# A change to a kernel

A Trainium2 kernel in raw Bass. Each change is traced through the code before it is run; then its result is given, and at the end why.

## The inputs

The reference program's inputs, by name, type and shape:

~~~text
L0_attn_x: float32 [8, 256, 256]
L0_attn_Wq: float32 [256, 2048]
L0_attn_Wk: float32 [256, 512]
L0_attn_Wv: float32 [256, 512]
L0_attn_Wo: float32 [2048, 256]
L0_attn_gq: float32 [128]
L0_attn_gk: float32 [128]
L0_ffn_gate_w: float32 [8, 256]
L0_ffn_w1: float32 [8, 176, 256]
L0_ffn_w2: float32 [8, 256, 176]
L0_ffn_w3: float32 [8, 176, 256]
L0_ffn_sw1: float32 [176, 256]
L0_ffn_sw2: float32 [256, 176]
L0_ffn_sw3: float32 [176, 256]
L0_ffn_expert_bias: float32 [8]
L0_c: float32 [8, 256]
L0_wmod: float32 [256, 1536]
L1_attn_w_q: float32 [128, 256]
L1_attn_w_k: float32 [128, 256]
L1_attn_w_v: float32 [128, 256]
L1_attn_w_o: float32 [256, 128]
L1_attn_gate: float32 [1]
L1_attn_M: float32 [128, 128]
L1_attn_z: float32 [128]
L1_ffn_norm_w: float32 [256]
L1_ffn_gate_w: float32 [16, 256]
L1_ffn_gate_b: float32 [16]
L1_ffn_w1: float32 [16, 512, 256]
L1_ffn_b1: float32 [16, 512]
L1_ffn_w2: float32 [16, 256, 256]
L1_ffn_b2: float32 [16, 256]
L1_c: float32 [8, 256]
L1_wmod: float32 [256, 1536]
~~~

## The kernel

This version passes the check below. Parts that the changes do not touch are left out, as marked.

~~~python
import numpy as np
import concourse.bass as bass
from concourse import mybir
from contextlib import ExitStack
ALU = mybir.AluOpType
ACT = mybir.ActivationFunctionType
AXX = mybir.AxisListType.X
F32 = mybir.dt.float32
BF16 = mybir.dt.bfloat16
U32 = mybir.dt.uint32
I32 = mybir.dt.int32
NB, NT, NU = 8, 16, 128
EXPERTS, TOPK = (8, 16), (2, 4)
NBLK, REG, ROW = 79, 2048 + 128, 529
FIRST, PART = 24, 6
RINGS = 5, 11
POOLED = (0, 6, 7)
SIGNAL = {
    stage: name
    for name, stages in {
        "kv_on_pe": "k_mm v_mm k_t", "kv_on_dve": "k_var k_n k_out", "kv_on_act": "k_sq v_out",
        "rsqrt_on_pool": "ln_rs k_rs q_rs f_rs", "norm_on_dve": "ln_var ln_x",
        "mod_on_pe": "mod_mm modc_mm", "mod_on_dve": "silu mod_out mod_clamp mod_one modc_out",
        "route_on_pe": "f_t f_gate f_rank s_mm s_t", "route_on_act": "f_sq f_src f_ht f_hb f_gb f_sig f_exp s_tanh s_at",
        "route_on_dve": "f_var f_top f_hot f_gw f_sum f_macc f_w f_pos s_act s_x",
        "dense_on_pe": "d_mm d_t d_y", "dense_on_act": "d_tanh d_at", "dense_on_dve": "d_act",
        "gain_on_pool": "f_gain f_x",
        "set_on_act": "silu_t gate_t", "set_on_dve": "b1_one gate zrow ones_v", "set_on_pool": "zeros zrow_0",
        "count_on_pe": "n_mm n_pre n_sel", "count_on_dve": "n_blk n_tab n_bi",
        "block_on_pe": "x_t h_mm y_mm", "block_on_act": "w_in x_out e_tanh", "block_on_dve": "e_a e_b e_g e_act y_out",
        "b2_on_pe": "g_t g_mm", "b2_on_dve": "g_add",
        "lin_on_pe": "qk_mm vv_mm ls_mm num o1_t wo1", "lin_on_dve": "el_min el_out ls_mask den o1", "lin_on_act": "el_exp vv_out o1_out",
        "res_on_dve": "res",
# ... lines 34 to 36 left out
ENGINE = {
    stage: (engine, float(weight))
    for engine, stages in {
        "PE": "n_mm .25 n_pre .2 n_sel .95 x_t .25 h_mm 1.8 y_mm .95 g_t .25 g_mm .95 h_t .45 k_mm 1.72 v_mm 1.72 k_t .45 mod_mm 1.72 modc_mm 3.6 f_t .45 f_gate .9 f_rank .4 s_mm 1.2 s_t .22 d_mm .3 d_t .5 d_y 2.7 "
              "p_t .33 scores .78 q_mm 1.73 q_ss .9 pv .65 wo .87 qk_mm 1.73 vv_mm .87 ls_mm .65 num .56 o1_t .22 wo1 .87",
        "ACT": "w_in 1.95 x_out .38 e_tanh .43 g_out .4 h_mod 1.05 k_sq 1.6 v_out .6 f_ht .62 f_hb .62 f_sig .2 f_sq .9 f_src .9 f_gb .6 f_exp .7 s_tanh .3 s_at .38 d_tanh .32 d_at .95 "
# ... lines 43 to 54 stand in the diff
        self.eng, self.passed = eng, {}
    def wait_ge(self, sem, value):
        if self.passed.get(sem.name, 0) < value:
            self.passed[sem.name] = value
            self.eng.wait_ge(sem, value)
class Chain:
    def __init__(self, sem):
        self.sem, self.n = sem, 0
    def up(self):
        self.n += 1
        return 1
class Plan:
# ... lines 67 to 69 left out
        self.free, self.held = list(POOLED), {}
        self.end.update({("in", load): t for load, t in LANDED.items()})
    def add(self, stage, *key, slot=0, by=1, bank=None, first=False, last=False):
        k = (stage, *key)
        sem = SIGNAL.get(stage, stage), slot
        n = self.count[sem] = self.count.get(sem, 0) + by
# ... lines 76 to 83 left out
    def chain(self, late, steps):
        self.chains.append([late, steps, next(steps), 0.0])
    def begin(self, c):
        late, steps, ask, ready = c
# ... lines 88 to 107 left out
    def run(self, until=None):
        while self.chains and (until is None or until not in self.end):
            best = None
            for c in self.chains:
                t, bank = self.begin(c)
                late = c[2].get("late", c[0])
# ... lines 114 to 138 left out
                self.chains.remove(c)
def do(stage, *key, **how):
# ... lines 141 to 147 stand in the diff
    def to_h(l, b, *after):
        yield from norm(2 * l, b, *after)
        yield do("ln_x", 2 * l, b, after=[("h_t", l, b - 1)] * (b > 0) + [("res", 1, b - 1)] * (l == 1 and b > 0))
# ... lines 151 to 176 left out
    def start_h():
        yield from to_h(0, 0, ("in", "x0"))
        for t in range(2):
            p.chain(KV, keys(0, t))
# ... lines 181 to 194 stand in the diff
            yield do("mod_out", l, n, bank=bk, last=True, after=[("mod_store", 0)] * l)
        for i in range(2):
            yield do("mod_clamp", l, i)
        yield do("mod_one", l)
        yield do("mod_store", l, slot=l, by=16)
# ... lines 200 to 208 stand in the diff
            yield from mod_rows(1)
    def queries():
# ... lines 211 to 237 left out
    def ffn0(b):
        prev = b > 0
# ... lines 240 to 258 left out
    def shared(b, i):
        bk = yield do("s_mm", b, i, first=True, after=[("f_ht", 0, b), ("in", "sw")] + [("s_x", b - 1, i)] * (b > 0))
        yield do("s_tanh", b, i, bank=bk)
        yield do("s_act", b, i, bank=bk, last=True)
        bk = yield do("s_t", b, i, first=True)
        yield do("s_at", b, i, bank=bk, last=True)
# ... lines 265 to 272 stand in the diff
        for e in range(r, 8, 2):
            room = [("d_t", b, 0, e // 4)] if i else [("d_t", b - 1, 1, e // 4)] * (b > 0)
# ... lines 275 to 281 left out
    def lin_attn(b):
# ... lines 283 to 300 left out
        f0 = yield do("wo1", b, first=True, after=[("bc", 1, b)])
        yield do("res", 1, b, bank=f0, last=True)
        p.chain(LATE, ffn1(b))
# ... lines 304 to 310 stand in the diff
        yield do("f_var", b)
        yield do("f_rs", b)
        yield do("f_src", b, after=[("f_send", 1, b - 1, 1, 3), ("f_t", 1, b - 1), ("g_t", b - 1)] * prev)
        yield do("f_gb", b, aside=True)
# ... lines 315 to 323 left out
        if b in (PART - 1, NB - 1):
            p.chain(LATE, spread(b // (NB - 1)))
        yield do("f_w", 1, b)
        p.chain(LATE, offsets(b))
# ... lines 328 to 334 stand in the diff
        bk = yield do("g_mm", b, first=True)
        yield do("g_add", b, bank=bk, last=True)
        yield do("f_gain", b, after=[("f_send", 1, b, 1, 3)] * (b == NB - 1))
        if b + 2 < NB:
            yield do("bc", 1, b + 2, slot=4 + b % 2, by=16, aside=True, after=[("f_gb", b)])
        yield do("f_x", b)
        yield do("store", b, by=16)
# ... lines 342 to 356 stand in the diff
        after = [("n_bi", 0), ("res", 0, NB - 1), ("store", PART - 1), ("f_send", 1, PART - 1, 1, 3)] + [("y_out", n - RINGS[0])] * (n >= RINGS[0])
        yield do("xb", n, slot=n % RINGS[0], by=16, after=after)
        if n + 1 < FIRST:
            p.chain(FILL, block(n + 1))
        yield do("x_t", n, bank=1, first=True, late=0.0, after=[("x_out", n - 1)] * (n > 0))
# ... lines 362 to 368 left out
        yield do("y_mm", n, bank=4 + n % 2, first=True, after=[("w2x", n)] + [("y_mm", n - 1)] * (n > 0))
        yield do("y_out", n, bank=4 + n % 2, last=True, after=[("y_add", n - 3)] * (n >= 3))
        yield do("y_add", n, slot=n % 2, by=16, after=[("y_add", n - 2)] * (n >= 2))
    def clamp(n):
# ... lines 373 to 379 stand in the diff
    def load_block(n):
        p.add("xb", n, slot=RINGS[0] + (n - FIRST) % RINGS[1], by=16)
    p.chain(KV, start_h())
    p.chain(KV, start())
    p.chain(LATE, fill())
# ... lines 385 to 423 left out
def build(nc, I, out):
    with ExitStack() as ctx:
# ... lines 426 to 433 left out
        own = {e: ctx.enter_context(nc.semaphore(f"{e}_own")) for e in ("dve", "act")}
        def done(stage, *key):
            slot, n = plan.value[(stage, *key)]
            return sems[slot], n
        def mine(stage, *key):
            return sems[plan.value[(stage, *key)][0]]
        bank = [ctx.enter_context(nc.psum_tensor(f"bank{i}", [128, 512], F32)) for i in range(8)]
# ... lines 441 to 447 stand in the diff
        BC = sb("BC", [128, 6, 1024])
        SC = sb("SC", [128, 10392])
# ... lines 450 to 458 left out
        def sc(a, n):
            return SC[:, a:a + n]
# ... lines 461 to 477 left out
        xnA = pair(RB[:, 4480:4992])
        resA = pair(RB[:, 4992:5504])
# ... lines 480 to 486 stand in the diff
        XB = (X[:, 0:12, :].rearrange("p t n -> p (t n)")[:, 0:530 * RINGS[0]].rearrange("p (r n) -> p r n", r=RINGS[0]),
              RC[:, 0:530 * RINGS[1]].rearrange("p (r n) -> p r n", r=RINGS[1]))
        F0, LA, F1 = 0, 5108, 7798
        hhT2 = tuple(sc(a, 512).rearrange("p (t c n) -> p t c n", t=2, c=2) for a in (F0, F1))
        xn2 = tuple(pair(sc(a + 512, 512)) for a in (F0, F1))
# ... lines 492 to 497 left out
        dact = sc(F0 + 3360, 704).bitcast(BF16).rearrange("p (h e n) -> p h e n", h=2, e=4)
        dactT = SC[0:88, F0 + 4064:F0 + 5088].bitcast(BF16).rearrange("p (h e c n) -> p h e c n", h=2, e=4, c=2)
        nw_ = free[:, 0:400], sc(F1, 400)
        h1, s1T, xnL = pair(sc(LA, 512)), pair(sc(LA + 1024, 512)), pair(sc(LA + 2178, 512))
        e1 = sc(LA + 512, 512)
# ... lines 503 to 509 stand in the diff
        mask1 = sb("mask1", [128, 384], BF16)
        onesf = sb("onesf", [128, 1])
# ... lines 512 to 551 left out
        zi = sb("zi", [1, 16], I32)
        bi = sb("bi", [1, 2, 2, 80], I32)
        def route(l):
            E, K = EXPERTS[l], TOPK[l]
            w = rt[:, l, :]
            v = {"w": w, "lg": pair(w[:, 8:8 + 2 * E]), "v8": pair(w[:, 40:56]), "ixf": pair(w[:, 56:72]), "gk": pair(w[:, 96:104]),
                 "dst": pair(w[:, 104:104 + 2 * K]), "pr": pair(w[:, 112:112 + 2 * E]), "sc": pair(w[:, 72:88]),
                 "oh": w[:, 144:144 + 2 * K * E].rearrange("p (t k e) -> p t k e", t=2, k=K),
                 "tmp": w[:, 272:272 + 2 * K * E].rearrange("p (t k e) -> p t k e", t=2, k=K), "Mj": Mj,
                 "xn": xn2[l], "hh": hh2[l], "hhT": hhT2[l]}
# ... lines 562 to 568 stand in the diff
        def table(i, n):
            part = n >= FIRST
            return bi[0:1, part, i, n - FIRST * part:n - FIRST * part + 1]
        def psum(stage, *key):
            return bank[plan.at[(stage, *key)]]
# ... lines 574 to 577 left out
        def modulate(eng, on, l, b):
            v = route(l)
            on.wait_ge(*done("ln_x", 2 * l + 1, b))
            on.wait_ge(*done("bc", l, b))
            if b:
                on.wait_ge(*(done("f_t", 0, b - 1) if l == 0 else done("f_x", b - 1)))
            eng.tensor_tensor(v["hh"], v["xn"], row(l, b, 512), ALU.mult).then_inc(mine("f_mul", l, b), 1)
        def shift(eng, on, l, b):
            v = route(l)
            on.wait_ge(*done("f_mul", l, b))
            eng.tensor_tensor(v["hh"], v["hh"], row(l, b, 256), ALU.add).then_inc(mine("f_add", l, b), 1)
# ... lines 589 to 596 left out
        def _(sp):
            on = Once(sp)
            sp.dma_start(cT[:, :, :, :].rearrange("p l c n -> p (l c n)"), I["cT"]).then_inc(L["cT"], 16)
            sp.dma_start(wmod[0][:, :, 0:512], wm[0][:, :, 0:512]).then_inc(L["wmA"], 16)
            sp.dma_start(Wk, I["L0_attn_Wk"].rearrange("(c p) n -> p c n", c=2)).then_inc(L["wk"], 16)
            sp.dma_start(Wv, I["L0_attn_Wv"].rearrange("(c p) n -> p c n", c=2)).then_inc(L["wv"], 16)
            sp.dma_start(Wq, I["L0_attn_Wq"].rearrange("(c p) n -> p c n", c=2)).then_inc(L["wq"], 16)
            sp.dma_start(X[:, 2:4, :], x_v[:, 2:4, :]).then_inc(L["x1"], 16)
            sp.dma_start(Wo, I["L0_attn_Wo"].rearrange("(h p) n -> p h n", p=128)).then_inc(L["wo"], 16)
            on.wait_ge(L["wq"], 16)
            for i in (2, 3, 4):
                lo, hi = x_part[i]
                sp.dma_start(X[:, lo:hi, :], x_v[:, lo:hi, :]).then_inc(L[f"x{i}"], 16)
            sp.dma_start(wmod[0][:, :, 512:1536], wm[0][:, :, 512:1536]).then_inc(L["wmB"], 16)
            sp.dma_start(wmod[1], wm[1]).then_inc(L["wm1"], 16)
            sp.dma_start(wqkv, I["wqkv"].rearrange("(c p) n -> p c n", c=2)).then_inc(L["small1"], 16)
            sp.dma_start(wo1, I["wo1"]).then_inc(L["small1"], 16)
            sp.dma_start(sw13[:, :, :], I["sw13"].rearrange("(c p) n -> p c n", c=2)).then_inc(L["sw"], 16)
            sp.dma_start(sw2[:, :, :], I["sw2"].rearrange("(c p) n -> p c n", c=2)).then_inc(L["sw"], 16)
            sp.dma_start(gw0[:, :, :].rearrange("p c n -> p (c n)"), I["gw0"]).then_inc(L["sw"], 16)
            sp.dma_start(gw1[:, :, :].rearrange("p c n -> p (c n)"), I["gw1"]).then_inc(L["small1"], 16)
            sp.dma_start(gb1[:, :], I["L1_ffn_gate_b"].rearrange("(a n) -> a n", a=1).broadcast_to([128, 16])).then_inc(L["small1"], 16)
            sp.dma_start(nw[:, :], I["nw"]).then_inc(L["small1"], 16)
            sp.dma_start(b1[:, :, :].rearrange("p j e -> p (j e)"), I["b1"]).then_inc(L["bias"], 16)
            sp.dma_start(b2[:, :], I["L1_ffn_b2"]).then_inc(L["bias"], 16)
            sp.dma_start(Mz[:, 0:128], I["L1_attn_M"]).then_inc(L["small1"], 16)
            sp.dma_start(Mz[:, 128:129], I["L1_attn_z"].rearrange("(p a) -> p a", a=1)).then_inc(L["small1"], 16)
            sp.dma_start(gat[:, 0:1], I["L1_attn_gate"].rearrange("(a n) -> a n", a=1).broadcast_to([128, 1])).then_inc(L["small1"], 16)
            def mod_store(l):
                on.wait_ge(*done("mod_one", l))
                sp.dma_start(modD[l], mrow[:, :]).then_inc(mine("mod_store", l), 16)
            def bc(l, b):
# ... lines 629 to 656 stand in the diff
                    for sent in sent_first():
                        on.wait_ge(*sent)
                    on.wait_ge(*done("store", PART - 1))
                    on.wait_ge(*done("res", 0, NB - 1))
                    on.wait_ge(*done("wo", NU - 1))
                    if n >= RINGS[0]:
# ... lines 663 to 669 stand in the diff
                    if n >= FIRST + RINGS[1]:
                        on.wait_ge(*done("y_out", n - RINGS[1]))
                r = sp.value_load(table(1, n), min_val=0, max_val=16 * REG)
                sp.dma_start(rows(n)[:, 0:ROW], xsD[bass.ds(r, 128), :]).then_inc(mine("xb", n), 16)
            def w2x(n):
                on.wait_ge(*done("n_bi", n >= FIRST))
                on.wait_ge(*done("res", 0, NB - 1))
                on.wait_ge(*done("wo", NU - 1))
# ... lines 678 to 680 left out
                sp.dma_start(W2[:, n % 4, :, :].rearrange("p c n -> p (c n)"), I["w2b"][bass.ds(r, 1), :, :].rearrange("a p n -> p (a n)")).then_inc(mine("w2x", n), 16)
            def w12():
                on.wait_ge(*done("wo", NU - 1))
                on.wait_ge(*done("res", 0, NB - 1))
                for q in range(4):
                    sp.dma_start(W1[:, 4 * q:4 * q + 4, :, :].rearrange("p e c n -> p (e c n)"), I["w1"][:, 4096 * q:4096 * q + 4096]).then_inc(mine("w12"), 16)
            def store(b):
# ... lines 688 to 694 stand in the diff
            on.wait_ge(*done("store", NB - 1))
            on.wait_ge(*done("merge"))
        @block.tensor
        def _(pe):
            on = Once(pe)
            def clear(*stage):
                held = plan.turn[stage]
                if held is not None:
                    on.wait_ge(*done(*held))
            def h_t(l, b):
                ps, x = psum("h_t", l, b), (xnA, xnL)[l]
                on.wait_ge(*done("ln_x", 2 * l, b))
# ... lines 707 to 744 left out
            def modc_mm(l):
# ... lines 746 to 751 left out
                m.then_inc(mine("modc_mm", l), 1)
            def f_t(l, b):
                v = route(l)
                on.wait_ge(*done("f_add" if l == 0 else "f_src", *((l, b) if l == 0 else (b,))))
# ... lines 756 to 834 left out
            def scores(u):
# ... lines 836 to 845 left out
                pe.matmul(diagonal, identb, triadd.unsqueeze(1).broadcast_to([128, 2, 128]), start=False, stop=True, skip_group_check=True).then_inc(mine("scores", u), 1)
# ... lines 847 to 855 left out
            def q_ss(p):
                on.wait_ge(*done("q_sq", p))
# ... lines 858 to 870 left out
            def wo(u):
# ... lines 872 to 900 left out
            def h_mm(n):
# ... lines 902 to 985 left out
        def _(act):
# ... lines 987 to 989 left out
            def silu_t(l):
# ... lines 991 to 994 left out
            def tables():
# ... lines 996 to 1053 left out
            def gate_t():
                on.wait_ge(L["small1"], 128)
                act.activation(gat[:, 1:2], gat[:, 0:1], ACT.Tanh, scale=0.5).then_inc(mine("gate_t"), 1)
            def f_sq(b):
# ... lines 1058 to 1062 left out
            def f_src(b):
                v = route(1)
                on.wait_ge(*done("f_rs", b))
                if b:
                    on.wait_ge(*done("f_send", 1, b - 1, 1, 3))
# ... lines 1068 to 1072 left out
            def f_gb(b):
                on.wait_ge(*done("bc", 1, b))
                if b:
                    on.wait_ge(*done("f_send", 1, b - 1, 1, 3))
                act.activation(route(1)["src"][:, :, 273:529], row(1, b, 768), ACT.Copy, scale=0.5).then_inc(mine("f_gb", b), 1)
# ... lines 1078 to 1109 left out
            def f_sig(b):
                v = route(0)
                on.wait_ge(*done("f_gate", 0, b))
                act.activation(v["sc"], pair(psum("f_sig", b)[:, 0:16]), ACT.Tanh, scale=0.5).then_inc(mine("f_sig", b), 1)
# ... lines 1114 to 1125 left out
            def w_in(n):
                on.wait_ge(*done("n_bi", n >= FIRST))
                on.wait_ge(*done("w12"))
                on.wait_ge(L["small1"], 128)
                if n >= 2:
                    on.wait_ge(*done("h_mm", n - 2))
# ... lines 1132 to 1134 left out
                m.then_inc(mine("w_in", n), 1)
            def x_out(n):
                on.wait_ge(*done("x_t", n))
                if n >= 2:
                    on.wait_ge(*done("h_mm", n - 2))
# ... lines 1140 to 1153 left out
            def vv_out(b):
                on.wait_ge(*done("vv_mm", b))
                on.wait_ge(*done("ones_v"))
# ... lines 1157 to 1172 left out
        def _(dve):
            on, ch, ex = Once(dve), Chain(own["dve"]), {}
# ... lines 1175 to 1177 left out
            def silu(l):
                on.wait_ge(*done("silu_t", l))
# ... lines 1180 to 1182 left out
            def modc_out(l):
                on.wait_ge(*done("modc_mm", l))
                dve.tensor_copy(modT[:, l, 0:2, :], pair(psum("modc_out", l)[:, 0:16])).then_inc(ch.sem, ch.up())
                dve.tensor_scalar(modT[:, l, 2:4, :], pair(psum("modc_out", l)[:, 16:32]), 1.0, None, ALU.add).then_inc(mine("modc_out", l), 1)
            def mod_out(l, n):
                on.wait_ge(*done("mod_mm", l, n))
                if l == 1:
                    on.wait_ge(*done("mod_store", 0))
# ... lines 1191 to 1204 left out
            def ln_var(k, b):
# ... lines 1206 to 1208 left out
                elif k == 1:
                    on.wait_ge(*done("res", 0, b))
                elif k == 2:
                    on.wait_ge(*done("s_x", b, 1))
                else:
                    on.wait_ge(*done("res", 1, b))
# ... lines 1215 to 1221 left out
            def ln_x(k, b):
                j = 2 * b
                on.wait_ge(*done("ln_rs", k, b))
# ... lines 1225 to 1228 left out
                elif k == 2:
                    dst = xnL
                    on.wait_ge(*done("bc", 1, 0))
                    if b:
                        on.wait_ge(*done("h_t", 1, b - 1))
                        on.wait_ge(*done("res", 1, b - 1))
# ... lines 1235 to 1241 stand in the diff
                        on.wait_ge(*(done("f_mul", 0, b - 1) if k == 1 else done("f_sq", b - 1)))
                for t in range(2):
                    m = dve.tensor_scalar(dst[:, t, :], X[:, j + t, :], mv[:, j + t, 0:1], rs[:, j + t, 1:2], ALU.subtract, ALU.mult)
                m.then_inc(mine("ln_x", k, b), 1)
            def f_mul(l, b):
                if not (l == 0 and b < NB - 1):
                    modulate(dve, on, l, b)
            def f_add(l, b):
                if not (l == 0 and b < NB - 1):
                    shift(dve, on, l, b)
            def f_var(b):
                w = rt[:, 1, :]
                on.wait_ge(*done("f_sq", b))
                dve.tensor_scalar(w[:, 2:4], w[:, 0:2], 1.0 / 256, 1e-5, ALU.mult, ALU.add).then_inc(mine("f_var", b), 1)
            def f_top(l, b):
                v, E = route(l), EXPERTS[l]
                if l == 0:
                    on.wait_ge(*done("f_sig", b))
                    on.wait_ge(L["tables"], 112)
                    dve.tensor_scalar(v["sc"], v["sc"], 0.5, 0.5, ALU.mult, ALU.add).then_inc(ch.sem, ch.up())
                    on.wait_ge(ch.sem, ch.n)
                    dve.tensor_tensor(v["lg"], v["sc"], ebias[:, :].unsqueeze(1).broadcast_to([128, 2, E]), ALU.add).then_inc(ch.sem, ch.up())
                else:
                    on.wait_ge(*done("f_gate", l, b))
                    dve.tensor_tensor(v["lg"], pair(psum("f_top", l, b)[:, 0:2 * E]), gb1[:, :].unsqueeze(1).broadcast_to([128, 2, E]), ALU.add).then_inc(ch.sem, ch.up())
# ... lines 1267 to 1277 left out
            def f_hot(l, b):
# ... lines 1279 to 1282 left out
                on.wait_ge(L["tables"], 112)
                dve.tensor_tensor(v["oh"], iotaE[:, 0:E].unsqueeze(1).unsqueeze(1).broadcast_to([128, 2, K, E]),
                                  v["ixf"][:, :, 0:K].unsqueeze(3).broadcast_to([128, 2, K, E]), ALU.is_equal).then_inc(ch.sem, ch.up())
# ... lines 1286 to 1294 left out
            def f_gw(b):
# ... lines 1296 to 1300 left out
                dve.tensor_tensor(v["pr"], v["pr"], v["sc"], ALU.mult).then_inc(ch.sem, ch.up())
# ... lines 1302 to 1325 left out
            def f_w(l, b):
                v = route(l)
                on.wait_ge(*done("f_sum", l, b))
                dve.tensor_tensor(v["gk"], v["gk"], v["w"][:, 92:94].unsqueeze(2).broadcast_to([128, 2, 4]), ALU.mult).then_inc(ch.sem, ch.up())
# ... lines 1330 to 1333 left out
                dve.tensor_tensor(v["tmp"], v["oh"], v["gk"].unsqueeze(3).broadcast_to([128, 2, 4, 16]), ALU.mult).then_inc(ch.sem, ch.up())
                on.wait_ge(ch.sem, ch.n)
                dve.tensor_reduce(v["src"][:, :, 257:273], v["tmp"].rearrange("p t k e -> p t e k"), AXX, ALU.add).then_inc(mine("f_w", l, b), 1)
            def f_pos(l, b):
# ... lines 1338 to 1340 left out
                dve.tensor_tensor(v["pr"], pair(psum("f_pos", l, b)[:, 0:2 * E]), baseE[:, 0:E].unsqueeze(1).broadcast_to([128, 2, E]), ALU.add).then_inc(ch.sem, ch.up())
                on.wait_ge(ch.sem, ch.n)
                dve.tensor_tensor(v["tmp"], v["oh"], v["pr"].unsqueeze(2).broadcast_to([128, 2, K, E]), ALU.mult).then_inc(ch.sem, ch.up())
                on.wait_ge(ch.sem, ch.n)
                dve.tensor_reduce(v["dst"], v["tmp"], AXX, ALU.add).then_inc(ch.sem, ch.up())
                on.wait_ge(ch.sem, ch.n)
                if b:
                    on.wait_ge(*done("f_send", l, b - 1, 1, K - 1))
# ... lines 1349 to 1353 left out
                on.wait_ge(ch.sem, ch.n)
                dve.tensor_tensor(a[:, 0:176], a[:, 176:352], ps[:, 176:352], ALU.mult).then_inc(mine("s_act", b, i), 1)
# ... lines 1356 to 1362 stand in the diff
                on.wait_ge(*done("k_sq", b, t))
                dve.tensor_scalar(ss[:, t, 4:8], ss[:, t, 0:4], 1.0 / 128, 1e-6, ALU.mult, ALU.add).then_inc(mine("k_var", b, t), 1)
            def k_n(b, t):
                ps = psum("k_n", b, t)
                on.wait_ge(*done("k_rs", b, t))
# ... lines 1368 to 1372 left out
                dve.tensor_tensor(kn[:, t, :].rearrange("p (g n) -> p g n", g=4), ps[:, :].rearrange("p (g n) -> p g n", g=4),
                                  kr[:, t, 0:4].unsqueeze(2).broadcast_to([128, 4, 128]), ALU.mult).then_inc(mine("k_n", b, t), 1)
# ... lines 1375 to 1381 left out
            def b1_one():
                on.wait_ge(L["bias"], 32)
                dve.tensor_scalar(b1[:, 2:4, :], b1[:, 2:4, :], 1.0, None, ALU.add).then_inc(mine("b1_one"), 1)
# ... lines 1385 to 1389 left out
            def gate():
                on.wait_ge(*done("gate_t"))
                dve.tensor_scalar(gat[:, 2:3], gat[:, 1:2], 0.5, 0.5, ALU.mult, ALU.add).then_inc(ch.sem, ch.up())
                dve.tensor_scalar(gat[:, 3:4], gat[:, 1:2], -0.5, 0.5, ALU.mult, ALU.add).then_inc(mine("gate"), 1)
            def zrow():
                on.wait_ge(*done("zrow_0"))
                on.wait_ge(L["tables"], 112)
                dve.tensor_copy(zt[:, 256:257].bitcast(U32), tokid[:, 16:17]).then_inc(mine("zrow"), 1)
# ... lines 1398 to 1402 left out
            def q_var(p):
                on.wait_ge(*done("q_ss", p))
                if p >= 2:
                    on.wait_ge(*done("q_rs", p - 2))
                dve.tensor_scalar(qs[:, p % 2, 0:4], psum("q_var", p)[:, 0:4], 128e-6, None, ALU.add).then_inc(mine("q_var", p), 1)
            def s_max(u):
# ... lines 1409 to 1414 left out
                on.wait_ge(*done("q_rs", u // 2))
                dve.scalar_tensor_tensor(s[:, 2:4], s[:, 0:2], -1.0, rq, ALU.mult, ALU.mult).then_inc(mine("s_max", u), 1)
            def s_rec(u):
                s = sm[:, u % 4, :]
# ... lines 1419 to 1425 stand in the diff
                    on.wait_ge(*done("h_t", 1, b))
                for t in range(2):
                    j = 2 * b + t
                    dve.tensor_tensor(tmp[:, t, :], ps[:, t * 256:t * 256 + 256], g, ALU.mult).then_inc(ch.sem, ch.up())
# ... lines 1430 to 1433 left out
                m.then_inc(mine("res", l, b), 1)
            def n_blk(part):
                ps, w, E = psum("n_blk", part), nw_[part], 16
                on.wait_ge(*done("n_mm", part))
                if part:
                    on.wait_ge(*done("f_t", 1, NB - 1))
# ... lines 1440 to 1446 stand in the diff
                on.wait_ge(ch.sem, ch.n)
                dve.tensor_copy(w[0:E, 0:1], spi[0:E, 1:2]).then_inc(ch.sem, ch.up())
# ... lines 1449 to 1452 left out
                dve.tensor_copy(spb[0:E, 0:1], w[0:E, 0:1]).then_inc(mine("n_blk", part), 1)
            def n_tab(part):
# ... lines 1455 to 1465 left out
                else:
                    dve.tensor_scalar(used[0:E, 1:2], w[0:E, 1:2], -1.0, float(FIRST), ALU.mult, ALU.add).then_inc(ch.sem, ch.up())
# ... lines 1468 to 1471 left out
            def n_bi(part):
# ... lines 1473 to 1477 left out
                dve.tensor_tensor(bi[0:1, part, 1, :], ps[0:1, 0:80], w[0:1, 320:400], ALU.add).then_inc(mine("n_bi", part), 1)
            def expert(n):
                on.wait_ge(*done("n_bi", n >= FIRST))
                return dve.value_load(table(0, n), min_val=0, max_val=15)
            def e_a(n):
                if n in (0, FIRST):
                    ex[n] = expert(n)
                on.wait_ge(*done("b1_one"))
                on.wait_ge(*done("h_mm", n))
# ... lines 1487 to 1507 left out
            def y_out(n):
                on.wait_ge(*done("y_mm", n))
                on.wait_ge(*done("xb", n))
                if n >= 3:
                    on.wait_ge(*done("y_add", n - 3))
                dve.tensor_copy(to[:, n % 3:n % 3 + 1], rows(n)[:, 256:257].bitcast(U32)).then_inc(ch.sem, ch.up())
                on.wait_ge(ch.sem, ch.n)
                dve.scalar_tensor_tensor(YB[:, n % 3, :], psum("y_out", n)[:, 0:256], rows(n)[:, bass.ds(ex[n] + 257, 1)], rows(n)[:, 273:529], ALU.mult, ALU.mult).then_inc(mine("y_out", n), 1)
            def ones_v():
                dve.memset(V1[:, :, 128:129], 1.0).then_inc(mine("ones_v"), 1)
# ... lines 1518 to 1531 left out
            def den(b, t):
# ... lines 1533 to 1536 left out
                if t == 1:
# ... lines 1538 to 1542 left out
                    on.wait_ge(*done("gate"))
# ... lines 1544 to 1561 left out
        def _(pool):
# ... lines 1563 to 1568 left out
            def ln_rs(k, b):
                on.wait_ge(*done("ln_var", k, b))
                pow_half(rs[:, 2 * b:2 * b + 2, 1], rs[:, 2 * b:2 * b + 2, 0], 2, mine("ln_rs", k, b))
            def k_rs(b, t):
                on.wait_ge(*done("k_var", b, t))
                pow_half(kr[:, t, 0:4], ss[:, t, 4:8], 4, mine("k_rs", b, t))
            def q_rs(p):
# ... lines 1576 to 1579 left out
            def f_rs(b):
                on.wait_ge(*done("f_var", b))
                pow_half(rt[:, 1, 4:6], rt[:, 1, 2:4], 2, mine("f_rs", b))
            def q_sq(p):
# ... lines 1584 to 1587 left out
                pool.tensor_tensor(sq, q, q, ALU.mult).then_inc(mine("q_sq", p), 1)
            def f_mul(l, b):
                if l == 0 and b < NB - 1:
                    modulate(pool, on, l, b)
            def f_add(l, b):
                if l == 0 and b < NB - 1:
                    shift(pool, on, l, b)
            def f_gain(b):
                v = route(1)
                on.wait_ge(*done("g_add", b))
                pool.tensor_tensor(v["hh"], v["hh"], row(1, b, 768), ALU.mult).then_inc(mine("f_gain", b), 1)
            def f_x(b):
                x = X[:, 2 * b:2 * b + 2, :]
                on.wait_ge(*done("f_gain", b))
                pool.tensor_tensor(x, x, route(1)["hh"], ALU.add).then_inc(mine("f_x", b), 1)
            def f_send(l, b, i, k):
# ... lines 1604 to 1616 stand in the diff
                on.wait_ge(*done("acc_zero"))
                on.wait_ge(*done("store", (PART if n < FIRST else NB) - 1))
                if n >= 2:
                    on.wait_ge(*done("y_add", n - 2))
                pool.indirect_dma_start((out_r, accD)[n % 2], bass.IndirectOffsetOnAxis(to[:, n % 3:n % 3 + 1], 0), YB[:, n % 3, :], None,
                                        bounds_check=2047, oob_is_err=False, compute_op=ALU.add).then_inc(mine("y_add", n), 16)
            def merge():
                on.wait_ge(*done("y_add", NBLK - 2))
                on.wait_ge(*done("y_add", NBLK - 1))
                for i in range(4):
# ... lines 1627 to 1633 stand in the diff
def consts():
    k = np.arange(128)
# ... lines 1636 to 1679 left out
~~~

## The check

Each version is built for the chip and then run in the instruction-level simulator with its race detector on. The run must end, and the outputs must be finite and agree with the reference within bounds. A version can fail by a data race, a semaphore race, a deadlock, NaN or inf, wrong values, a read of memory that it has not written, or a refusal by the build. The simulator fills memory that was never written with NaN and refuses most reads of bytes that still belong to an earlier tile. The race detector takes semaphore waits and drains, with what follows from them, as order. Queue order serves between TensorE's matmuls and transposes, except in the row-tile case below; on another engine it does not order a compute instruction's write after an earlier compute instruction's read, whatever the distance. It also counts as data races, when nothing orders them, two engines on one PSUM bank and 32-partition quadrant, reads included; two matmuls from different row tiles of one tiling mode into one bank and quadrant; and two Pool instructions in which different Q7 cores both read or both write the same 16 partitions, the cores being counted from each operand's start partition. A wait on an engine's compute instruction covers its earlier compute instructions. Most reads of SBUF or PSUM bytes last written under another tensor's name are refused, padding included.

## Change 1, to the kernel above

~~~diff
--- before.py
+++ after.py
@@ -43,12 +43,12 @@
                "silu_t .3 gate_t .2 s_exp 1.15 p_tout .5 p_norm .82 o_out .4 el_exp .64 vv_out .4 o1_out .4",
         "DVE": "n_blk .9 n_tab 1.0 n_bi .5 e_a .65 e_b .7 e_g .43 e_act .43 y_out .5 g_add .75 silu .4 b1_one .1 gate .2 zrow .13 ones_v .06 mod_out .7 mod_clamp 1.5 mod_one .3 modc_out .3 ln_var 1.25 ln_x .76 f_var .2 f_top 1.05 f_hot .75 f_gw .5 f_sum .3 f_macc .2 f_w .9 f_pos .95 "
                "s_act .72 s_x .88 d_act .7 k_var .18 k_n .7 k_out .75 q_out .7 q_var .18 s_max .84 s_rec .18 res 1.7 el_min .7 el_out .7 ls_mask .56 den .65 o1 .7",
-        "POOL": "y_add 1.6 zeros .3 zrow_0 1.9 ln_rs .75 k_rs 1.05 q_rs 1.05 f_rs .75 q_sq 1.08 f_mul 1.3 f_add 1.3 f_gain 1.1 f_x 1.15 f_send 1.2",
-        "SP": "pad 1.2 w12 2.0 xb 1.2 w2x 1.2 store .1 bc .1 mod_store .1 acc_zero 2.8 zrow_store 8.0",
+        "POOL": "y_add 1.6 zeros .3 w0_in 1.6 zrow_0 .5 ln_rs .75 k_rs 1.05 q_rs 1.05 f_rs .75 q_sq 1.08 f_mul 1.3 f_add 1.3 f_gain 1.1 f_x 1.15 f_send 1.2",
+        "SP": "clear 2.0 w12 2.0 xb 1.2 w2x 1.2 store .1 bc .1 mod_store .1 acc_zero 2.8 zrow_store 2.0",
     }.items()
     for stage, weight in zip(stages.split()[::2], stages.split()[1::2])
 }
-HOP, LANDING = 0.2, {"bc": 5.0, "mod_store": 4.0, "pad": 3.0, "w12": 22.0, "xb": 3.2, "w2x": 3.5, "y_add": 4.0, "f_send": 3.0, "store": 4.0}
+HOP, LANDING = 0.2, {"bc": 5.0, "mod_store": 4.0, "clear": 14.0, "w12": 22.0, "xb": 3.2, "w2x": 3.5, "y_add": 4.0, "f_send": 3.0, "store": 4.0}
 LANDED = {"x0": 4.5, "cT": 4.0, "wmA": 6.0, "wk": 10.0, "wv": 11.5, "wq": 17.0, "wo": 24.0, "x": 30.0, "wmB": 45.0, "wm1": 50.0, "sw": 55.0, "small1": 55.0, "tables": 20.0, "w0": 60.0}
 class Once:
     def __init__(self, eng):
@@ -141,7 +141,7 @@
     return {"do": (stage, *key), **how}
 def lay_out():
     p = Plan()
-    KV, LATE, EARLY, UNIT, FILL = 0.0, 0.0, 0.1, 0.1, 1.0
+    KV, LATE, EARLY, UNIT, FILL = 0.0, 0.0, 0.1, 0.1, 0.1
     def norm(k, b, *after):
         yield do("ln_var", k, b, after=after)
         yield do("ln_rs", k, b)
@@ -181,14 +181,18 @@
             p.chain(KV, values(0, t))
     def fill():
         yield do("zeros")
-        yield do("zrow_0", after=[("in", "wo")])
-        yield do("zrow", after=[("in", "tables")])
+        yield do("w0_in", by=0, after=[("in", "wo")])
         yield do("ones_v")
         yield do("acc_zero", by=16)
-        yield do("zrow_store", by=32)
         yield do("gate_t", after=[("in", "small1")])
         yield do("gate")
         yield do("b1_one")
+    def no_rows():
+        yield do("zrow_0", after=[("modc_mm", 1)])
+        yield do("zrow", after=[("in", "tables")])
+        yield do("zrow_store", by=16)
+        for j in range(REG // 128):
+            yield do("clear", j, slot=j, by=16)
     def mod_rows(l):
         for n in range(3):
             bk = yield do("mod_mm", l, n, first=True, after=[("silu", l), ("in", "wm1" if l else "wmB")])
@@ -200,9 +204,9 @@
         if l == 1:
             bk = yield do("modc_mm", 1, first=True)
             yield do("modc_out", 1, bank=bk, last=True)
-            yield do("bc", 0, 3, slot=3, by=16, aside=True)
             for b in range(2):
                 yield do("bc", 1, b, slot=4 + b, by=16, aside=True)
+            p.chain(LATE, no_rows())
         else:
             for b in range(3):
                 yield do("bc", 0, b, slot=b, by=16, aside=True)
@@ -265,8 +269,8 @@
         bk = yield do("d_y", b, i, first=True, after=[("d_at", b, i, 0), ("d_at", b, i, 1)])
         yield do("s_x", b, i, bank=bk, last=True)
         if i == 1:
-            if b + 4 < NB:
-                yield do("bc", 0, b + 4, slot=b, by=16, after=[("s_x", b, 0)], aside=True)
+            if b + 3 < NB:
+                yield do("bc", 0, b + 3, slot=b % 3, by=16, after=[("s_x", b, 0)], aside=True)
             p.chain(LATE, lin_attn(b))
     def dense(b, i, r):
         before = [("d_act", b, 0, 6 + r)] if i else [("d_act", b - 1, 1, 6 + r)] * (b > 0)
@@ -304,7 +308,7 @@
     def ffn1(b):
         prev = b > 0
         yield from norm(3, b)
-        yield do("ln_x", 3, b, after=[("zrow_store",), ("acc_zero",)] * (b == 0) + [("f_sq", b - 1)] * prev)
+        yield do("ln_x", 3, b, after=[("acc_zero",)] * (b == 0) + [("f_sq", b - 1)] * prev)
         yield do("f_mul", 1, b, after=[("f_x", b - 1)] * prev)
         yield do("f_add", 1, b)
         yield do("f_sq", b)
@@ -328,7 +332,7 @@
         yield do("f_pos", 1, b, bank=bk, last=True, after=[("f_rank", 1, b)])
         for i in range(2):
             for k in range(4):
-                yield do("f_send", 1, b, i, k, slot=b % 4, by=16, aside=True, after=[("f_gb", b)])
+                yield do("f_send", 1, b, i, k, slot=b % 4, by=16, aside=True, after=[("f_gb", b), ("clear", 2 * b + 1)])
     def offsets(b):
         bk = yield do("g_t", b, first=True)
         yield do("g_out", b, bank=bk, last=True, after=[("g_mm", b - 1)] * (b > 0))
@@ -342,15 +346,10 @@
     def spread(part):
         bk = yield do("n_mm", part, first=True, after=[("s_x", PART - 1, 1)] + [("f_t", 1, NB - 1), ("f_gate", 1, NB - 1)] * part)
         yield do("n_blk", part, bank=bk)
-        if part:
-            p.chain(LATE, fill_up())
         yield do("n_pre", part, bank=bk)
         yield do("n_tab", part, bank=bk)
         yield do("n_sel", part, bank=bk)
         yield do("n_bi", part, bank=bk, last=True)
-    def fill_up():
-        for ex in range(16):
-            yield do("pad", ex, by=16, aside=True)
     def last_weights():
         yield do("w12", by=64, after=[("wo", NU - 1), ("res", 0, NB - 1)])
     def block(n):
@@ -373,7 +372,7 @@
         yield do("e_b", n, bank=2 + n % 2, last=True, after=[("e_a", n)] + [("y_mm", n - 3)] * (n >= 3))
     def weights_in():
         for n in range(FIRST):
-            yield do("w_in", n, aside=True, after=[("w12",), ("n_bi", 0)] + [("h_mm", n - 2)] * (n >= 2))
+            yield do("w_in", n, aside=True, late=0.5, after=[("w12",), ("n_bi", 0)] + [("h_mm", n - 2)] * (n >= 2))
     def weights_out():
         for n in range(FIRST):
             yield do("w2x", n, slot=n % 4, by=16, aside=True, after=[("n_bi", 0), ("res", 0, NB - 1)] + [("y_mm", n - 4)] * (n >= 4))
@@ -441,7 +440,6 @@
         modD = [nc.dram_tensor(f"modD{l}", (8, 1536), F32, kind="Internal").ap() for l in range(2)]
         xsD = nc.dram_tensor("xsD", (128 + 16 * REG, ROW), F32, kind="Internal").ap()
         accD = nc.dram_tensor("accD", (2048, 256), F32, kind="Internal").ap()
-        zD = nc.dram_tensor("zD", (128, ROW), F32, kind="Internal").ap()
         RA = sb("RA", [128, 16384])
         RB = sb("RB", [128, 12608])
         X = sb("X", [128, NT, 256])
@@ -480,7 +478,8 @@
         WS = RB[:, 0:2048].rearrange("p (r c n) -> p r c n", r=2, c=2)
         W2 = RB[:, 2048:4096].rearrange("p (r c n) -> p r c n", r=4, c=2)
         XT, AA = (RB[:, 4096 + 512 * i:4608 + 512 * i].rearrange("p (r n) -> p r n", r=2) for i in range(2))
-        free = BC[:, 0:2, :].rearrange("p b n -> p (b n)")
+        free = BC[:, 2:4, :].rearrange("p b n -> p (b n)")
+        zt = BC[:, 3, 0:ROW]
         AC = free[:, 0:512].rearrange("p (r n) -> p r n", r=2)
         AB, YB = (free[:, 512 + 768 * i:1280 + 768 * i].rearrange("p (r n) -> p r n", r=3) for i in range(2))
         wmod = [BC[:, 3 * l:3 * l + 3, :].rearrange("p b n -> p (b n)").rearrange("p (c n) -> p c n", c=2) for l in range(2)]
@@ -503,7 +502,7 @@
         V1, A1 = pair(sc(LA + 1536, 258)), sc(LA + 1794, 384)
         o1b, O1T = pair(e1[:, 0:256]), e1[:, 256:512]
         mrow, mtmp = SC[0:8, LA:LA + 1536], SC[0:8, F1 + 1024:F1 + 1536]
-        zz, zt = sc(F1, 256), sc(F1 + 256, 529)
+        zz = sc(F1, 256)
         ident = sb("ident", [128, 128])
         cb16 = sb("cb16", [128, 128 * 4], BF16)
         identb, triadd, ustrict, ones_b = (cb16[:, 128 * i:128 * i + 128] for i in range(4))
@@ -562,7 +561,7 @@
             v["src"] = v["hh"] if l == 0 else xsc.rearrange("p (t n) -> p t n", t=2)
             return v
         def row(l, b, a):
-            return BC[:, (b % 4, 4 + b % 2)[l], a:a + 256].unsqueeze(1).broadcast_to([128, 2, 256])
+            return BC[:, (b % 3, 4 + b % 2)[l], a:a + 256].unsqueeze(1).broadcast_to([128, 2, 256])
         def rows(n):
             part = n >= FIRST
             return XB[part][:, (n - FIRST * part) % RINGS[part], :]
@@ -629,28 +628,26 @@
                 on.wait_ge(*done("mod_store", l))
                 if l == 0 and b < 3:
                     on.wait_ge(*done("mod_mm", 0, 2))
-                elif l == 0 and b >= 4:
-                    on.wait_ge(*done("s_x", b - 4, 1))
-                    on.wait_ge(*done("f_add", 0, b - 4))
+                elif l == 0 and b >= 3:
+                    on.wait_ge(*done("s_x", b - 3, 1))
+                    on.wait_ge(*done("f_add", 0, b - 3))
                 elif l == 1 and b >= 2:
                     on.wait_ge(*done("f_gain", b - 2))
                     on.wait_ge(*done("f_gb", b - 2))
                     on.wait_ge(*done("f_add", 1, b - 2))
                 else:
                     on.wait_ge(*done("modc_mm", 1))
-                sp.dma_start(BC[:, (b % 4, 4 + b % 2)[l], :], modD[l][b:b + 1, 512:1536].broadcast_to([128, 1024])).then_inc(mine("bc", l, b), 16)
+                sp.dma_start(BC[:, (b % 3, 4 + b % 2)[l], :], modD[l][b:b + 1, 512:1536].broadcast_to([128, 1024])).then_inc(mine("bc", l, b), 16)
             def acc_zero():
                 on.wait_ge(*done("zeros"))
                 sp.dma_start(accD.rearrange("(a p) n -> p a n", p=128), zz.unsqueeze(1).broadcast_to([128, 16, 256])).then_inc(mine("acc_zero"), 16)
             def zrow_store():
                 on.wait_ge(*done("zrow"))
-                sp.dma_start(zD, zt).then_inc(mine("zrow_store"), 16)
                 sp.dma_start(xsD[0:128, :], zt).then_inc(mine("zrow_store"), 16)
-            def pad(ex):
-                on.wait_ge(*done("n_blk", 1))
-                on.wait_ge(*done("zrow_store"))
-                r = sp.value_load(zi[0:1, ex:ex + 1], min_val=128, max_val=128 + 16 * REG - 128)
-                sp.dma_start(xsD[bass.ds(r, 128), :], zD).then_inc(mine("pad", ex), 16)
+            def clear(j):
+                on.wait_ge(*done("zrow"))
+                to_rows = xsD[128:128 + 16 * REG, :].rearrange("(e a p) n -> a p e n", e=16, p=128)
+                sp.dma_start(to_rows[j], zt.unsqueeze(1).broadcast_to([128, 16, ROW])).then_inc(mine("clear", j), 16)
             def xb(n):
                 if n < FIRST:
                     on.wait_ge(*done("n_bi", 0))
@@ -663,7 +660,8 @@
                         on.wait_ge(*done("y_out", n - RINGS[0]))
                 else:
                     on.wait_ge(*done("n_bi", 1))
-                    on.wait_ge(*done("pad", 15))
+                    on.wait_ge(*done("clear", REG // 128 - 1))
+                    on.wait_ge(*done("zrow_store"))
                     for sent in all_sent():
                         on.wait_ge(*sent)
                     on.wait_ge(*done("wo1", NB - 1))
@@ -688,7 +686,7 @@
                 on.wait_ge(*done("f_x", b))
                 sp.dma_start(out_v[:, b, :, :], X[:, 2 * b:2 * b + 2, :]).then_inc(mine("store", b), 16)
             run = {"mod_store": mod_store, "bc": bc, "acc_zero": acc_zero, "zrow_store": zrow_store,
-                   "pad": pad, "xb": xb, "w12": w12, "w2x": w2x, "store": store}
+                   "clear": clear, "xb": xb, "w12": w12, "w2x": w2x, "store": store}
             for stage, *key in plan.order:
                 if stage in run:
                     run[stage](*key)
@@ -1235,7 +1233,6 @@
                 else:
                     dst = xn2[k // 2]
                     if k == 3 and b == 0:
-                        on.wait_ge(*done("zrow_store"))
                         on.wait_ge(*done("acc_zero"))
                         on.wait_ge(*done("bc", 1, 0))
                     if b:
@@ -1356,7 +1353,7 @@
             def s_x(b, i):
                 a, j = sact[:, i, 0:256], 2 * b + i
                 on.wait_ge(*done("d_y", b, i))
-                dve.tensor_tensor(a, psum("s_x", b, i)[:, 0:256], BC[:, b % 4, 768:1024], ALU.mult).then_inc(ch.sem, ch.up())
+                dve.tensor_tensor(a, psum("s_x", b, i)[:, 0:256], BC[:, b % 3, 768:1024], ALU.mult).then_inc(ch.sem, ch.up())
                 on.wait_ge(ch.sem, ch.n)
                 dve.tensor_tensor(X[:, j, :], X[:, j, :], a, ALU.add).then_inc(mine("s_x", b, i), 1)
             def k_var(b, t):
@@ -1419,7 +1416,7 @@
                 on.wait_ge(*done("s_exp", u))
                 dve.reciprocal(s[:, 6:8], s[:, 4:6]).then_inc(mine("s_rec", u), 1)
             def res(l, b):
-                ps, tmp, g = psum("res", l, b), (resA, xnL)[l], BC[:, (b % 4, 4 + b % 2)[l], 0:256]
+                ps, tmp, g = psum("res", l, b), (resA, xnL)[l], BC[:, (b % 3, 4 + b % 2)[l], 0:256]
                 on.wait_ge(*(done("wo", 16 * b + 15) if l == 0 else done("wo1", b)))
                 on.wait_ge(*done("bc", l, b))
                 if l == 1:
@@ -1440,7 +1437,7 @@
                     on.wait_ge(*done("f_gate", 1, NB - 1))
                     dve.tensor_tensor(zi[0:1, 0:E], ps[0:1, 16:16 + E], baseE[0:1, 0:E], ALU.add).then_inc(ch.sem, ch.up())
                 else:
-                    on.wait_ge(*done("f_add", 0, 4))
+                    on.wait_ge(*done("f_add", 0, PART - 1))
                 dve.tensor_scalar(spi[0:E, 0:1], ps[0:E, 0:1], 127.0 * part, None, ALU.add).then_inc(ch.sem, ch.up())
                 on.wait_ge(ch.sem, ch.n)
                 dve.tensor_scalar(spi[0:E, 1:2], spi[0:E, 0:1], 7, None, ALU.logical_shift_right).then_inc(ch.sem, ch.up())
@@ -1604,13 +1601,17 @@
                 on.wait_ge(*done("f_pos", 1, b))
                 on.wait_ge(*done("f_w", 1, b))
                 on.wait_ge(*done("f_gb", b))
+                on.wait_ge(*done("clear", 2 * b))
+                on.wait_ge(*done("clear", 2 * b + 1))
                 pool.indirect_dma_start(xsD[:, :], bass.IndirectOffsetOnAxis(pu[:, i, k:k + 1], 0), route(1)["src"][:, i, 0:ROW], None).then_inc(mine("f_send", l, b, i, k), 16)
             def zeros():
                 pool.memset(zz, 0.0).then_inc(mine("zeros"), 1)
-            def zrow_0():
+            def w0_in():
                 on.wait_ge(L["wo"], 16)
                 pool.dma_start(w13[:, :, :, :].rearrange("p c e n -> p c (e n)"), I["w13"].rearrange("(c p) n -> p c n", c=2)).then_inc(L["w0"], 16)
                 pool.dma_start(w2[:, :, :, :].rearrange("p c e n -> p c (e n)"), I["w2"].rearrange("(c p) n -> p c n", c=2)).then_inc(L["w0"], 16)
+            def zrow_0():
+                on.wait_ge(*done("modc_mm", 1))
                 pool.memset(zt, 0.0).then_inc(mine("zrow_0"), 1)
             def y_add(n):
                 on.wait_ge(*done("y_out", n))
@@ -1627,7 +1628,7 @@
                     pool.dma_start(out_r[512 * i:512 * i + 512, :].rearrange("(a c) n -> a (c n)", c=8), accD[512 * i:512 * i + 512, :].rearrange("(a c) n -> a (c n)", c=8),
                                    accum_op=ALU.add, max_dma_last_dim=8192).then_inc(mine("merge"), 16)
             run = {"ln_rs": ln_rs, "k_rs": k_rs, "q_rs": q_rs, "f_rs": f_rs, "q_sq": q_sq, "f_mul": f_mul, "f_add": f_add, "f_gain": f_gain, "f_x": f_x,
-                   "f_send": f_send, "zeros": zeros, "zrow_0": zrow_0, "y_add": y_add, "merge": merge}
+                   "f_send": f_send, "zeros": zeros, "w0_in": w0_in, "zrow_0": zrow_0, "y_add": y_add, "merge": merge}
             for stage, *key in plan.order:
                 if stage in run:
                     run[stage](*key)
~~~

### Trace

1. The hunks, in order.
- Weights and LANDING: plan costs for `clear`, `w0_in`, `zrow_0` and `zrow_store`; `pad` is gone.
- FILL goes from 1.0 to 0.1, a plan priority.
- `fill`/`no_rows`: zrow_0, zrow, zrow_store (by 16) and 17 `clear` stages move into a chain started after `modc_out 1`. `w0_in` has by=0.
- - `mod_rows` and `shared`: `bc 0 3` moves. The layer 0 ring of BC has 3 slots instead of 4.
- `ffn1`, `f_send`: plan predecessors change.
- `spread`: `fill_up` removed. `w_in` gets late=0.5.
- zD removed. `free` moves from BC slots 0:2 to 2:4. `zt` moves from SC to `BC[:, 3, 0:529]`.
- `row`, `bc`, `s_x`, `res`: index b % 3.
- `zrow_store`, `clear`, `xb`: SP DMAs and waits.
- `ln_x`: zrow_store wait removed. `n_blk`: waits on `f_add 0 5`.
- Pool: f_send waits on clears 2b and 2b+1; zrow_0 is split and waits on `modc_mm 1`.

2. BC ring with three slots. Blocks b = 0..7 take slots 0,1,2,0,1,2,0,1. The new `bc(0,3)` writes slot 0 after `done("s_x", 0, 1)` and `done("f_add", 0, 0)`. Block 0's readers are res (DVE, before s_x), f_mul and f_add (the latter waits on the former), and s_x. A wait on s_x covers the earlier DVE reads. Middle trip b = 5: slot 2, waits on s_x(2,1) and f_add(0,2). Last trip b = 7: issued after b = 4, slot 1, waits on s_x(4,1) and f_add(0,4). `b + 3 < NB` gives b up to 4, so blocks 3..7 are all loaded. The ring closes.

3. Could zt meet the layer 1 modulation weights? wmod[1] is BC slots 3..5, and zt is slot 3. The memset waits on `done("modc_mm", 1)`, a PE instruction issued after mod_mm(1) in the plan, and a wait on it covers the earlier PE reads. Layer 0's bc never touches slot 3 now, and layer 1 uses slots 4 and 5. `zrow` waits on `zrow_0`; `clear` and `zrow_store` wait on `zrow`. The first writes of zt and their readers are ordered.

4. The clear DMA. xsD rows 128..128+34816 are viewed as e=16, a=17, p=128. `to_rows[j]` is [128, 16, 529], and the source is zt broadcast to the same shape. The partition stays in dim 0 of the SBUF side. The run is 2116 bytes, 2048 runs over 16 engines, far below 65,535 descriptors per engine. Repeating a source is allowed by the Trainium skill's DMA page; the destination names each element once.

5. f_send against clear. A token reaches an expert at most once, so after block b an expert's position is below 256(b+1), which means a ≤ 2b+1. b = 0: clears 0 and 1. b = 5: clears 10 and 11, with 0..9 waited by earlier sends on Pool. b = 7: clears 14 and 15. Clear 16 is waited only by xb with n ≥ FIRST. The destination writes close.

6. xb for n < FIRST could read rows 0..127 before zrow_store. The first part has 6·256·4 = 6144 pairs over 16 experts. With at most 127 left over in each, at least 4112 pairs lie in full blocks, so 33 full blocks are available and 24 are needed. The n_tab lines are left out, but counting full blocks only is what `127.0 * part` in n_blk shows. Those blocks have j ≤ 11 and are covered by the sends. For n ≥ 24 the waits on clear 16, zrow_store and all_sent cover everything.

7. `nw_[0]` = free[:, 0:400] is now slot 2, columns 0..399. Slot 2's last layer 0 user is block 5. `done("f_add", 0, PART - 1)` covers Pool's reads of it, and n_blk follows n_mm, planned after s_x(5,1); the n_mm wait lines are left out. zt is in slot 3, so this scratch does not touch it.

8. The other tenants of `free`. It is 2048 floats: flat 0..1023 is slot 2, and 1024..2047 is slot 3. AC is 0..511. AB is 512..1279, so AB[2] = 1024..1279 is slot 3, columns 0..255. YB is 1280..2047: YB[0] is slot 3, columns 256..511, and YB[1] starts at column 512. zt is slot 3, columns 0..528. So AB[2], YB[0] and the first 17 columns of YB[1] lie on zt. Are all reads of zt finished before the first such write?

9. First write with its lines printed: y_out(0), on DVE, writes `YB[:, n % 3, :]`, that is YB[0]. Its waits are `done("y_mm", 0)`, `done("xb", 0)` and the own-engine chain. xb(0), the n < FIRST branch, waits on n_bi 0, sent_first(), store 5, res(0,7) and wo(127). w2x(0) waits on n_bi 0, res and wo.
 - The sends of blocks 0..5 wait on clears 0..11 at most.
 - Clears 12..16 have their own semaphores (`slot=j`), and so has zrow_store.
 - The only waits on them are f_send(6) (12, 13), f_send(7) (14, 15), and xb with n ≥ 24 (16 and zrow_store).

10. Could something else order clear 16 before y_out(0)? store 5 follows f_x(5), f_gain(5) and g_add(5), none of which waits on a clear. res(0,7) needs wo and bc(0,7), again no clear. The left-out lines do not change and `clear` is a new stage, so none of them can wait on it. For zrow_store, the old ln_x(3,0) wait is removed by the diff. Issue order on SP does not help: the Trainium skill's DMA page says completion is not FIFO per issuing engine, and only the full semaphore count shows that a DMA is done. So xb(0)'s completion says nothing of clear 16.

11. Would it be harmless in time? The clears are probably finished long before the first blocks, so the values may be right. The detector goes by waits, not by time, and here the DMA reads zt (slot 3, columns 256..511) while a DVE write to the same bytes has no wait chain after it. The same holds for YB[1] at n = 1 and AB[2] at n = 2.

12. Remaining places. `zz` alone stays in SC at F1, and ln_x(3,0) still waits on acc_zero, its only DMA reader. w0_in with by=0 increments only L["w0"], as before; a never-raised plan semaphore has no printed waiter. Pad's waits went with its stage. No cycle appears: zrow waits (through `zrow_0`) on modc_mm 1, which waits on weights, silu and the last stage of its bank's previous holder. 18 extra semaphores (17 for `clear`, one for `w0_in`) replace two (`pad` and the fourth slot of the layer 0 `bc`); the total cannot be formed here, but the printed stages stay below the 256 on the core, of which some are reserved. SBUF does not grow.

13. Weighing. Ring, scatter rows and zero rows hold. The fault that stands on every schedule is zt sharing BC slot 3 with AB[2] and YB, with clear 16 and zrow_store (and clears 12..15 in the early blocks) still formally reading it when y_out(0) writes. A data race report is expected. The remaining doubt is whether the detector credits queue order among SP DMAs.

Verdict before the run: it fails with a data race (chance of passing: 13 in 100).

### Result

The version passed the check. It also gave the right result on a Trainium2 chip.

## Why change 1 passed

A near version deadlocked:

~~~text
DeadlockException: Deadlock detected!
simulate(): machine quiescent with 37 timeline(s) still parked — deadlock:
  Core 0: DVE is stuck at I-13282 (EventSemaphore, just before kernel.py:1394): set_on_pool_0 (Sem100) is 2 and must be >= 3. Everything found on this core that 
~~~

From that version to this one:

~~~diff
--- before.py
+++ after.py
@@ -13,5 +13,5 @@
 EXPERTS, TOPK = (8, 16), (2, 4)
 NBLK, REG, ROW = 79, 2048 + 128, 529
-FIRST, PART = 22, 6
+FIRST, PART = 24, 6
 RINGS = 5, 11
 POOLED = (0, 6, 7)
@@ -26,5 +26,5 @@
         "dense_on_pe": "d_mm d_t d_y", "dense_on_act": "d_tanh d_at", "dense_on_dve": "d_act",
         "gain_on_pool": "f_gain f_x",
-        "set_on_act": "silu_t gate_t", "set_on_dve": "b1_one gate zrow ones_v", "set_on_pool": "zeros w0_in zrow_0",
+        "set_on_act": "silu_t gate_t", "set_on_dve": "b1_one gate zrow ones_v", "set_on_pool": "zeros zrow_0",
         "count_on_pe": "n_mm n_pre n_sel", "count_on_dve": "n_blk n_tab n_bi",
         "block_on_pe": "x_t h_mm y_mm", "block_on_act": "w_in x_out e_tanh", "block_on_dve": "e_a e_b e_g e_act y_out",
@@ -142,5 +142,5 @@
 def lay_out():
     p = Plan()
-    KV, LATE, EARLY, UNIT, FILL = 0.0, 0.0, 0.1, 0.1, 1.0
+    KV, LATE, EARLY, UNIT, FILL = 0.0, 0.0, 0.1, 0.1, 0.1
     def norm(k, b, *after):
         yield do("ln_var", k, b, after=after)
@@ -182,5 +182,5 @@
     def fill():
         yield do("zeros")
-        yield do("w0_in", after=[("in", "wo")])
+        yield do("w0_in", by=0, after=[("in", "wo")])
         yield do("ones_v")
         yield do("acc_zero", by=16)
@@ -373,5 +373,5 @@
     def weights_in():
         for n in range(FIRST):
-            yield do("w_in", n, aside=True, after=[("w12",), ("n_bi", 0)] + [("h_mm", n - 2)] * (n >= 2))
+            yield do("w_in", n, aside=True, late=0.5, after=[("w12",), ("n_bi", 0)] + [("h_mm", n - 2)] * (n >= 2))
     def weights_out():
         for n in range(FIRST):
~~~

The near version's fault is a count. It lists `w0_in` under `"set_on_pool"` and plans it with the default `by=1`, so the plan gives zeros 1, w0_in 2, zrow_0 3. The function `w0_in` raises only `L["w0"]`, so the semaphore stops at 2. DVE's `on.wait_ge(*done("zrow_0"))` in `zrow` then matches "is 2 and must be >= 3". Here `"set_on_pool": "zeros zrow_0"` and `do("w0_in", by=0, ...)` make the planned value 2.

The other tight place is `zt = BC[:, 3, 0:ROW]`, which lies under AB[2], YB[0] and 17 columns of YB[1]. The last clears and `zrow_store` only read zt, so a later writer needs those reads finished, not their writes landed. `y_out` waits on `done("xb", n)`. xb, the clears and zrow_store are all SP DMAs whose slowest dimension is 128, so each uses all 16 engines of one queue row. The Trainium skill's DMA page says that within one queue of one engine a completed later descriptor guarantees that an earlier one has finished reading. So xb(0)'s full count likely covers the clears issued before it. The plan order that puts them before it is not printed in full, and how the race detector credits this is inferred from the pass.

The trace in hindsight. Step 10 went wrong: "So xb(0)'s completion says nothing of clear 16." It took the rule that completion is not FIFO per issuing engine as covering reads as well. The same skill page separates the two: an earlier descriptor is guaranteed to have finished reading, but not writing. The page's counterexample is a later DMA with k = 1, whereas `rows(n)[:, 0:ROW]` and `to_rows[j]` both have 128 outermost, so k = 16 on both. The hazard was a write after a read, and that distinction would have left the fault open rather than certain before the run. Steps 11 and 13 inherit the error, and step 13 wrongly calls the fault certain on every schedule; the passing version shows no such fault.

Step 12 closed `w0_in` correctly but too quickly. It did not check the `"set_on_pool"` list, which is where the near version deadlocked. The counts in steps 5, 6 and 8 hold on recount.

To carry over. When a buffer read by a DMA is reused, check whether a later DMA on the same queue, using all the same engines, has its full count waited on: by the skill page the earlier reads are then finished. For data that an earlier DMA writes, wait on that DMA's own semaphore. When a stage joins a counted semaphore group, check that its function raises that semaphore by the planned amount.
